# Moving the layer-0 attention terms into the edge-count loop, with a separate iota semaphore, a coarser edge sample and a stricter ring wait

A Trainium2 kernel in raw Bass, reviewed for correctness before it was run.

## The reference

~~~python
import numpy as np
import jax
import jax.numpy as jnp
def _softmax(x, axis=-1):
    return jax.nn.softmax(x, axis=axis)
def _gelu(x):
    return jax.nn.gelu(x, approximate=True)
def _silu(x):
    return jax.nn.silu(x)
def _sigmoid(x):
    return jax.nn.sigmoid(x)
def _layernorm(x, axis=-1, eps=1e-05):
    m = jnp.mean(x, axis=axis, keepdims=True)
    v = jnp.var(x, axis=axis, keepdims=True)
    return (x - m) / jnp.sqrt(v + eps)
def _scatter_add(tgt, idx, src, axis=0):
    return tgt.at[idx].add(src)
def _segment_sum(src, seg, n):
    return jax.ops.segment_sum(src, seg, n)
kernel_name = 'mk_gnn_preln_d2_gnn_r32_e39a25'
def setup_inputs(seed: int=0):
    np.random.seed(seed)
    _w = jnp.asarray
    def _rec_inputs():
        import jax
        import jax.numpy as jnp
        _gk = jax.random.key(seed)
        x = -0.000202 + 1 * jax.random.normal(jax.random.fold_in(_gk, 1), (3125, 128), jnp.float32)
        _s = jax.random.randint(jax.random.fold_in(_gk, 2), (50000,), 0, 3125, jnp.int32)
        _d = jax.random.randint(jax.random.fold_in(_gk, 3), (50000,), 0, 3125, jnp.int32)
        _loop = jnp.arange(3125, dtype=jnp.int32)
        src = jnp.concatenate([_s, _d, _loop])
        dst = jnp.concatenate([_d, _s, _loop])
        _o = jnp.argsort(dst, stable=True)
        src = src[_o]
        dst = dst[_o]
        edge_attr_64 = -5.16925e-05 + 1.00005 * jax.random.normal(jax.random.fold_in(_gk, 11), (103125, 64), jnp.float32)
        return (x, src, dst, edge_attr_64)
    x, src, dst, edge_attr_64 = _rec_inputs()
    def _L0_gnn_setup():
        import jax, jax.numpy as jnp
        import numpy as np
        NEG_SLOPE = 0.2
        def gat_layer(x, src, dst, W, a_src, a_dst, b, n_nodes):
            h = x @ W
            s = h @ a_src
            d = h @ a_dst
            e = jax.nn.leaky_relu(s[src] + d[dst], NEG_SLOPE)
            m = jax.ops.segment_max(e, dst, num_segments=n_nodes)
            m = jnp.where(jnp.isfinite(m), m, 0.0)
            ex = jnp.exp(e - m[dst])
            z = jax.ops.segment_sum(ex, dst, num_segments=n_nodes)
            alpha = ex / z[dst]
            out = jax.ops.segment_sum(alpha[:, None] * h[src], dst, num_segments=n_nodes)
            return out + b
        key = jax.random.key(seed)
        ks = jax.random.split(key, 12)
        N, E, F_IN, F_OUT = (50000, 25000, 128, 128)
        H = 2 * F_OUT
        x = jax.random.normal(ks[0], (N, F_IN), dtype=jnp.float32)
        edge_index = jax.random.randint(ks[1], (2, E), 0, N, dtype=jnp.int64)
        glorot = lambda k, shape: jax.random.uniform(k, shape, jnp.float32, -1.0, 1.0) * jnp.sqrt(6.0 / sum(shape))
        return {'x': x, 'edge_index': edge_index, 'W1': glorot(ks[2], (F_IN, H)), 'a_src1': glorot(ks[3], (H,)) * 0.1, 'a_dst1': glorot(ks[4], (H,)) * 0.1, 'b1': jnp.zeros((H,), jnp.float32), 'W2': glorot(ks[5], (H, F_OUT)), 'a_src2': glorot(ks[6], (F_OUT,)) * 0.1, 'a_dst2': glorot(ks[7], (F_OUT,)) * 0.1, 'b2': jnp.zeros((F_OUT,), jnp.float32)}
    _L0_gnn_all = _L0_gnn_setup()
    _L0_gnn_in = {k: v for k, v in _L0_gnn_all.items() if k in ('W1', 'a_src1', 'a_dst1', 'b1', 'W2', 'a_src2', 'a_dst2', 'b2')}
    del _L0_gnn_all
    def _L1_gnn_setup():
        import jax, jax.numpy as jnp
        import numpy as np
        NEG_SLOPE = 0.2
        key = jax.random.key(seed)
        ks = jax.random.split(key, 10)
        N, E, D, ED = (3125, 50000, 128, 64)
        x = jax.random.normal(ks[0], (N, D), dtype=jnp.float32)
        edge_index = jax.random.randint(ks[1], (2, E), 0, N, dtype=jnp.int32)
        edge_attr = jax.random.normal(ks[2], (E, ED), dtype=jnp.float32)
        s = 1.0 / np.sqrt(D)
        W = jax.random.normal(ks[3], (D, D), dtype=jnp.float32) * s
        att_src = jax.random.normal(ks[4], (D,), dtype=jnp.float32) * s
        att_dst = jax.random.normal(ks[5], (D,), dtype=jnp.float32) * s
        bias = jnp.zeros((D,), dtype=jnp.float32)
        We = jax.random.normal(ks[6], (ED, D), dtype=jnp.float32) / np.sqrt(ED)
        be = jnp.zeros((D,), dtype=jnp.float32)
        return {'x': x, 'edge_index': edge_index, 'edge_attr': edge_attr, 'W': W, 'att_src': att_src, 'att_dst': att_dst, 'bias': bias, 'We': We, 'be': be}
    _L1_gnn_all = _L1_gnn_setup()
    _L1_gnn_in = {k: v for k, v in _L1_gnn_all.items() if k in ('W', 'att_src', 'att_dst', 'bias', 'We', 'be')}
    del _L1_gnn_all
    return {'x': x, 'src': src, 'dst': dst, 'edge_attr_64': edge_attr_64, 'L0_gnn_W1': _L0_gnn_in['W1'], 'L0_gnn_a_src1': _L0_gnn_in['a_src1'], 'L0_gnn_a_dst1': _L0_gnn_in['a_dst1'], 'L0_gnn_b1': _L0_gnn_in['b1'], 'L0_gnn_W2': _L0_gnn_in['W2'], 'L0_gnn_a_src2': _L0_gnn_in['a_src2'], 'L0_gnn_a_dst2': _L0_gnn_in['a_dst2'], 'L0_gnn_b2': _L0_gnn_in['b2'], 'L1_gnn_W': _L1_gnn_in['W'], 'L1_gnn_att_src': _L1_gnn_in['att_src'], 'L1_gnn_att_dst': _L1_gnn_in['att_dst'], 'L1_gnn_bias': _L1_gnn_in['bias'], 'L1_gnn_We': _L1_gnn_in['We'], 'L1_gnn_be': _L1_gnn_in['be']}
def reference(x, src, dst, edge_attr_64, L0_gnn_W1, L0_gnn_a_src1, L0_gnn_a_dst1, L0_gnn_b1, L0_gnn_W2, L0_gnn_a_src2, L0_gnn_a_dst2, L0_gnn_b2, L1_gnn_W, L1_gnn_att_src, L1_gnn_att_dst, L1_gnn_bias, L1_gnn_We, L1_gnn_be):
    import jax
    import jax.numpy as jnp
    def _L0_gnn_ref(x, edge_index, W1, a_src1, a_dst1, b1, W2, a_src2, a_dst2, b2):
        import jax, jax.numpy as jnp
        import numpy as np
        NEG_SLOPE = 0.2
        def gat_layer(x, src, dst, W, a_src, a_dst, b, n_nodes):
            h = x @ W
            s = h @ a_src
            d = h @ a_dst
            e = jax.nn.leaky_relu(s[src] + d[dst], NEG_SLOPE)
            m = jax.ops.segment_max(e, dst, num_segments=n_nodes)
            m = jnp.where(jnp.isfinite(m), m, 0.0)
            ex = jnp.exp(e - m[dst])
            z = jax.ops.segment_sum(ex, dst, num_segments=n_nodes)
            alpha = ex / z[dst]
            out = jax.ops.segment_sum(alpha[:, None] * h[src], dst, num_segments=n_nodes)
            return out + b
        n_nodes = x.shape[0]
        loops = jnp.arange(n_nodes, dtype=edge_index.dtype)
        src = jnp.concatenate([edge_index[0], loops])
        dst = jnp.concatenate([edge_index[1], loops])
        h = gat_layer(x, src, dst, W1, a_src1, a_dst1, b1, n_nodes)
        h = jax.nn.relu(h)
        return gat_layer(h, src, dst, W2, a_src2, a_dst2, b2, n_nodes)
    def _L1_gnn_ref(x, edge_index, edge_attr, W, att_src, att_dst, bias, We, be):
        import jax, jax.numpy as jnp
        import numpy as np
        NEG_SLOPE = 0.2
        N = x.shape[0]
        edge_feat = edge_attr @ We + be
        h = x @ W
        loop = jnp.arange(N, dtype=edge_index.dtype)
        src = jnp.concatenate([edge_index[0], loop])
        dst = jnp.concatenate([edge_index[1], loop])
        a_s = h @ att_src
        a_d = h @ att_dst
        e = jax.nn.leaky_relu(a_s[src] + a_d[dst], NEG_SLOPE)
        seg_max = jax.ops.segment_max(e, dst, num_segments=N)
        e = jnp.exp(e - seg_max[dst])
        denom = jax.ops.segment_sum(e, dst, num_segments=N)
        alpha = e / (denom[dst] + 1e-16)
        out = jax.ops.segment_sum(h[src] * alpha[:, None], dst, num_segments=N)
        return out + bias
    edge_index = jnp.stack([src, dst])
    h = jnp.maximum(_layernorm(x, axis=-1), 0.0)
    x = x + _L0_gnn_ref(h, edge_index, L0_gnn_W1, L0_gnn_a_src1, L0_gnn_a_dst1, L0_gnn_b1, L0_gnn_W2, L0_gnn_a_src2, L0_gnn_a_dst2, L0_gnn_b2)
    h = jnp.maximum(_layernorm(x, axis=-1), 0.0)
    x = x + _L1_gnn_ref(h, edge_index, edge_attr_64, L1_gnn_W, L1_gnn_att_src, L1_gnn_att_dst, L1_gnn_bias, L1_gnn_We, L1_gnn_be)
    return x
_drawn_inputs = setup_inputs
def setup_inputs(seed=0):
    import zlib
    import numpy as np
    out = dict(_drawn_inputs(seed))
    spreads = {'L0_gnn_b1': (0.0, 0.1),
     'L0_gnn_b2': (0.0, 0.1),
     'L1_gnn_bias': (0.0, 0.1),
     'L1_gnn_be': (0.0, 0.1)}
    factors = {'L0_gnn_a_src1': 29.265,
     'L0_gnn_a_dst1': 64.0,
     'L0_gnn_a_src2': 64.0,
     'L0_gnn_a_dst2': 200.0,
     'L1_gnn_att_dst': 52.179}
    for name, (base, spread) in spreads.items():
        noise = np.random.default_rng([zlib.crc32(name.encode()), seed]).standard_normal(out[name].shape)
        drawn = base * np.exp(spread * noise) if base else spread * noise
        out[name] = jnp.asarray(drawn.astype(out[name].dtype))
    for name, factor in factors.items():
        out[name] = (out[name] * factor).astype(out[name].dtype)
    return out
~~~

## The kernel before

This version passed the check below.

Parts that the change does not touch are left out, as marked.

~~~python
from contextlib import ExitStack
import concourse.bass as bass
from concourse import mybir
def gat_stack_kernel(nc, x, edges, W1, a_src1, a_dst1, b1, W2, a_src2, a_dst2, b2,
                     W3, a_src3, a_dst3, b3, out):
    fp32, bf16 = mybir.dt.float32, mybir.dt.bfloat16
    i32, u8 = mybir.dt.int32, mybir.dt.uint8
    ALU, ACT, AX = mybir.AluOpType, mybir.ActivationFunctionType, mybir.AxisListType
    MAX_OVER_PARTITIONS = bass.bass_isa.ReduceOp.max
    N, D = x.shape
    E = edges.shape[0]
    H1 = W1.shape[1]
    KH = H1 // 128
    P = 125
    T = N // P
    WQ = 5
    NW = N // WQ
    WC = T * WQ
    WG = NW // P
    TW = P // WQ
    SLOTS = 256
    REAL = SLOTS - WQ
    KC = SLOTS // 128
    EP = E // P
    SAMPLE = 25
    NS = EP // SAMPLE
    CAP = 254
    CT = 5
    NC = T // CT
    CD = CT * P
    CW = CD // WQ
    RING = 5
    HW = D + 1
    AW = D + 2
    EX = EP + T
    U = 10
    EPS, SLOPE = 1e-5, 0.2
    SPAN_LIMIT = 110.0
    MAGIC = 12582912.0
    assert T * P == N and NW * WQ == N and WG * P == NW and EP * P == E and NS * SAMPLE == EP
    assert EX % U == 0 and WC == P
    x_v = x.rearrange("(t p) f -> p t f", p=P)
    out_v = out.rearrange("(t p) f -> p t f", p=P)
    rest_d = nc.dram_tensor("count_rest", (P, T, N), fp32).ap()
    ctx = ExitStack()
    with ctx:
        def sb(name, shape, dt=fp32):
            return ctx.enter_context(nc.sbuf_tensor(name, shape, dt))
        def sem(name):
            return ctx.enter_context(nc.semaphore(name))
        C = sb("C", [P, NW * WC], u8)
        C4 = C[:, :].rearrange("p (w t q) -> p w t q", t=T, q=WQ)
        xr = sb("xr", [P, T, D])
        hA = sb("hA", [P, T, HW])
        hB = sb("hB", [128, T * HW])
        hB3 = hB[0:P, :].rearrange("p (t f) -> p t f", f=HW)
        iota_t = hB[:, 0:P * TW * KC // 2].bitcast(bf16).rearrange("p (c n) -> p c n", c=P)
        scratch = sb("scratch", [128, 2 * P * TW * KC])
        edge_sb = sb("edge_sb", [P, EP, 2], i32)
        gathered = sb("gathered", [P, WG, SLOTS * 2], i32)
# ... lines 61 to 123 left out
        NSL = WG * SLOTS
# ... lines 125 to 127 left out
        OH = P * TW * KC
# ... lines 129 to 131 left out
        g_at = 6 * EX
        g_iota = scratch[0:P, g_at:g_at + WQ * WC]
        g_plane = scratch[0:P, g_at + 640:g_at + 640 + WQ * WC]
        g_hot = scratch[0:P, g_at + 1280:g_at + 1280 + U * 3 * P].bitcast(bf16).rearrange(
            "p (u k c) -> p u k c", u=U, k=6)
        ringA = [scratch[0:P, i * CD:(i + 1) * CD] for i in range(RING)]
        ringB = [scratch[0:P, (RING + i) * CD:(RING + i + 1) * CD] for i in range(RING)]
        at = 2 * RING * CD
        top_a = scratch[0:P, at:at + CD]
        rest_sb = scratch[0:P, at + CD:at + 2 * CD]
# ... lines 142 to 149 left out
        at += CD
        h1T = scratch[:, at:at + KH * CD].rearrange("p (k n) -> p k n", k=KH)
        assert at + KH * CD <= 2 * OH and g_at + 1280 + U * 3 * P <= 2 * OH and NS * NW <= 4 * OH
        ps = ctx.enter_context(nc.psum_tensor("ps", [128, 8 * 512], fp32))
        def tiles(at, n=CT, width=P, rows=P):
            return ps[0:rows, at:at + 128 * n].rearrange("p (t c) -> p t c", c=128)[:, :, 0:width]
        def acc_at(t):
            return 512 * (t // 3) + HW * (t % 3)
        ROWU, ROWV, WORK = 1024, 1024 + 128 * CT, 2560
        def new_at(t):
            return WORK + 512 * (t // 3) + AW * (t % 3)
        acc3 = [ps[0:P, 0:3 * HW].rearrange("p (t f) -> p t f", f=HW),
                ps[0:P, 512:512 + 2 * HW].rearrange("p (t f) -> p t f", f=HW)]
        new3 = [ps[0:P, WORK:WORK + 3 * AW].rearrange("p (t f) -> p t f", f=AW),
                ps[0:P, WORK + 512:WORK + 512 + 2 * AW].rearrange("p (t f) -> p t f", f=AW)]
        PREP, VEC, AB0, CNT, COV = 2560, 2048, 3200, 3584, 3648
        HALF = [(0, (TW + 1) // 2, 0), ((TW + 1) // 2, TW, 2048)]
        edges_in = sem("edges_in")
        x_in = sem("x_in")
        weights_in = sem("weights_in")
        consts = sem("consts")
        dve_consts = sem("dve_consts")
        samples_ok = sem("samples_ok")
        before_ok = sem("before_ok")
        before_sum = sem("before_sum")
        start_lin = sem("start_lin")
        starts_ok = sem("starts_ok")
        gather_in = sem("gather_in")
        keys_lin = sem("keys_lin")
        keys_ok = sem("keys_ok")
        covered_sum = sem("covered_sum")
        flag_ok = sem("flag_ok")
        keys_T = sem("keys_T")
        keys_sb = sem("keys_sb")
        prep_T = sem("prep_T")
        prep_sb = sem("prep_sb")
        prep_v = sem("prep_v")
        prep_done = sem("prep_done")
        hots_ok = sem("hots_ok")
        half_ok = [sem("half0_ok"), sem("half1_ok")]
        half_out = [sem("half0_out"), sem("half1_out")]
        ones_col = sem("ones_col")
        gen_lin = sem("gen_lin")
# ... lines 193 to 226 left out
        p_ready = sem("p_ready")
        pe_done = sem("pe_done")
        top_done = sem("top_done")
        top_T = sem("top_T")
# ... lines 231 to 236 left out
        feat_sb = sem("feat_sb")
        h1_ps = sem("h1_ps")
        h1_sb = sem("h1_sb")
        new_ps = sem("new_ps")
        new_sb = sem("new_sb")
        res_lin = sem("res_lin")
        x2_ready = sem("x2_ready")
        g_ready = sem("g_ready")
        y_ready = sem("y_ready")
        out_done = sem("out_done")
        rest_in = sem("rest_in")
        rest_e = sem("rest_e")
        rest_mx = sem("rest_mx")
        rest_p = sem("rest_p")
        rest_pe = sem("rest_pe")
        N_WEIGHTS, N_CONSTS = 15, 7
        TOPS_IN = [17, 12, 16]
        TOP_PE = [18, 13, 17]
        M_AT = [(19, 20, 20, 21), (15, 16, 17, 18), (18, 19, 20, 21)]
        ROWS_PE = [22, 20, 22]
        Z_AT = (4, 5, 6)
        STATS = (11, 12)
        POST_PE = [(8, 11, 14), (16, None, 20), (None, None, None)]
        POST_ACT = [(13, 16, 19), (18, 21, 24), (None, None, None)]
        LAYERS = 3
        h_of = [hA[:, :, :], hB3, hA[:, :, :]]
        new_of = [hB3, hA[:, :, :], None]
        def step_no(L, c, s):
            return (L * NC + c) * T + s
        block = ctx.enter_context(nc.Block())
        @block.sync
        def _(sp):
# ... lines 269 to 273 left out
            for k in range(KH):
                sp.dma_start(b1c[:, k:k + 1], b1[128 * k:128 * (k + 1)].unsqueeze(1)).then_inc(weights_in, 16)
            for i, a in enumerate((a_src1, a_dst1)):
                for k in range(KH):
                    sp.dma_start(av1[:, k, i:i + 1], a[128 * k:128 * (k + 1)].unsqueeze(1)).then_inc(weights_in, 16)
            for v, pair in ((av2, (a_src2, a_dst2)), (av3, (a_src3, a_dst3))):
                for i, a in enumerate(pair):
                    sp.dma_start(v[:, i:i + 1], a.unsqueeze(1)).then_inc(weights_in, 16)
            sp.dma_start(b2r[:, :], b2.unsqueeze(0).broadcast_to([P, D])).then_inc(weights_in, 16)
            sp.dma_start(b3r[:, :], b3.unsqueeze(0).broadcast_to([P, D])).then_inc(weights_in, 16)
            sp.wait_ge(flag_ok, 1)
            with sp.If(sp.value_load(general[0:1, 0:1], min_val=0, max_val=1)):
                with sp.Fori(0, P) as b:
                    first = sp.snap(b * WQ * WQ)
# ... lines 288 to 290 left out
            def rest_loads(L, c):
                with sp.If(sp.value_load(general[0:1, 0:1], min_val=0, max_val=1)):
                    sp.wait_ge(gen_stored, 16 * P)
                    with sp.Fori(0, T) as s:
                        tile, first = sp.snap(s + 0), sp.snap(c * CD)
                        sp.wait_ge(rest_pe, step_no(L, c, s))
                        sp.wait_ge(counts_done, 1)
                        sp.dma_start(rest_sb, rest_d[:, bass.ds(tile, 1), bass.ds(first, CD)].rearrange(
                            "p t d -> p (t d)")).then_inc(rest_in, 16)
            def store(c):
                sp.wait_ge(y_ready, c + 1)
                sp.dma_start(out_v[:, bass.ds(c * CT, CT), :], xr[:, bass.ds(c * CT, CT), :]).then_inc(out_done, 16)
            for L in range(LAYERS - 1):
                with sp.Fori(0, NC) as c:
                    rest_loads(L, c)
            for c in range(NC):
# ... lines 307 to 309 left out
            store(NC - 1)
            sp.wait_ge(out_done, 16 * NC)
        @block.gpsimd
        def _(pool):
            g = nc.gpsimd
            g.iota(win_dst, [[WQ, NW]], 0, channel_multiplier=0,
                   allow_small_or_imprecise_dtypes=True).then_inc(consts, 1)
            g.iota(win_base[:, :], [[WQ * P, WG]], 0, channel_multiplier=WQ,
                   allow_small_or_imprecise_dtypes=True).then_inc(consts, 1)
            g.iota(gath4[:, :, REAL:SLOTS, :], [[WQ * P, WG], [1, WQ], [0, 2]], 0,
                   channel_multiplier=WQ).then_inc(consts, 1)
            g.memset(ident[:, :], 1.0).then_inc(consts, 1)
            pool.wait_ge(consts, 4)
            g.affine_select(out=ident[:, :], in_=ident[:, :], compare_op=ALU.is_equal, fill=0.0, base=0,
                            pattern=[[-1, 128]], channel_multiplier=1).then_inc(consts, 1)
            g.iota(iota_t, [[1, P], [0, TW * KC]], 0, channel_multiplier=0,
                   allow_small_or_imprecise_dtypes=True).then_inc(consts, 1)
            g.memset(neghalf[:, :], -0.5).then_inc(consts, 1)
            pool.wait_ge(consts, N_CONSTS)
            pool.wait_ge(starts_ok, 1)
            for i in range(WG):
                g.indirect_dma_start(gathered[:, i, 0:2 * REAL], None, edges,
                                     bass.IndirectOffsetOnAxis(ap=start_i[:, i:i + 1], axis=0)
                                     ).then_inc(gather_in, 16)
            def norm_scalars(var, mean, r, nb, half, n):
                g.tensor_scalar(r, var, EPS, None, ALU.add).then_inc(ln_pool, 1)
                pool.wait_ge(ln_pool, n + 1)
                g.tensor_tensor(r, r, half, ALU.pow).then_inc(ln_pool, 1)
                g.tensor_scalar(nb, mean, -1.0, None, ALU.mult).then_inc(ln_pool, 1)
                pool.wait_ge(ln_pool, n + 3)
                g.tensor_tensor(nb, nb, r, ALU.mult).then_inc(ln_ready, 1)
            pool.wait_ge(ln_stats, 1)
            norm_scalars(mv[:, :, 1], mv[:, :, 0], rstd[:, :], nbias[:, :], neghalf[:, :], 0)
            pool.wait_ge(hots_ok, T)
            g.memset(hB3[:, :, D:HW], 1.0).then_inc(ones_col, 1)
# ... lines 345 to 365 left out
            def post(L, c):
# ... lines 367 to 374 left out
                else:
                    residual(L, c, b3r, y_ready)
            pool.wait_ge(weights_in, 16 * N_WEIGHTS)
            for L in range(LAYERS):
                extremes(L)
# ... lines 380 to 382 left out
        def _(dve):
# ... lines 384 to 390 left out
            dve.wait_ge(samples_ok, 1)
            dve.wait_ge(consts, N_CONSTS)
            for k in range(NS):
                v.tensor_scalar(before[:, k, :], win_dst, sampled[:, k:k + 1], None,
# ... lines 395 to 408 left out
            last.then_inc(ln_stats, 1)
            v.memset(hA[:, :, D:HW], 1.0).then_inc(dve_consts, 1)
            dve.wait_ge(gather_in, 16 * WG)
            src, dst = gath4[:, :, :, 0], gath4[:, :, :, 1]
# ... lines 413 to 416 left out
            v.tensor_scalar(k_hi, k_hi, MAGIC, MAGIC, ALU.add, ALU.subtract).then_inc(keys_lin, 1)
            dve.wait_ge(keys_lin, 2)
            v.tensor_scalar(k_in, k_dl, 0.0, None, ALU.is_ge).then_inc(keys_lin, 1)
            dve.wait_ge(keys_lin, 3)
            v.scalar_tensor_tensor(k_lo, k_hi, -float(P), src, ALU.mult, ALU.add).then_inc(keys_lin, 1)
            dve.wait_ge(keys_lin, 4)
            v.scalar_tensor_tensor(k_ok, k_dl, float(WQ - 1), k_in, ALU.is_le, ALU.mult).then_inc(keys_lin, 1)
            v.scalar_tensor_tensor(k_hi, k_hi, float(WQ), k_dl, ALU.mult, ALU.add).then_inc(keys_lin, 1)
            dve.wait_ge(keys_lin, 7)
            v.scalar_tensor_tensor(k_hi, k_hi, 1.0, k_ok, ALU.add, ALU.mult).then_inc(keys_ok, 1)
            v.tensor_reduce(covered[:, :], k_ok, AX.XY, ALU.add).then_inc(keys_ok, 1)
            dve.wait_ge(covered_sum, 1)
            v.tensor_scalar(covers[:, :], ps[0:P, COV:COV + 1], float(E + N), None, ALU.is_equal)
            v.tensor_scalar(general[0:1, 0:1], ps[0:1, COV:COV + 1], float(E + N), None,
                            ALU.not_equal).then_inc(flag_ok, 1)
            dve.wait_ge(keys_sb, 1)
            def one_hots(t, i, behind):
                if behind:
                    dve.wait_ge(half_ok[1], t - 1)
                for hot, key in ((hot_lo[i], key_lo), (hot_col[i], key_col)):
                    keys = key[:, bass.ds(t * TW, TW), :].rearrange("p w k -> p (w k)")
                    last = v.tensor_tensor(hot, keys.unsqueeze(1).broadcast_to([128, P, TW * KC]), iota_t,
                                           ALU.is_equal)
                last.then_inc(hots_ok, 1)
            one_hots(0, 0, False)
            one_hots(1, 1, False)
            with dve.Fori(2, T - 1, 2) as t:
                one_hots(t, 0, True)
                one_hots(t + 1, 1, True)
            one_hots(T - 1, 0, True)
            dve.wait_ge(half_out[0], T)
            dve.wait_ge(half_out[1], T)
            dve.wait_ge(flag_ok, 1)
            with dve.If(dve.value_load(general[0:1, 0:1], min_val=0, max_val=1)):
# ... lines 451 to 476 left out
                HAND = EX // U
                with dve.Fori(0, P) as b:
# ... lines 479 to 495 left out
                    last.then_inc(gen_plane, 1)
                    v.tensor_scalar(g_shift, g_shift, -float(WQ * WC), None, ALU.add).then_inc(gen_out, 1)
                    dve.wait_ge(gen_out, b + 1)
                dve.wait_ge(gen_stored, 16 * P)
            v.memset(rz[:, :], 0.0).then_inc(counts_done, 1)
            def scalars(L):
                a, b = ab[L][:, :, 0], ab[L][:, :, 1]
                dve.wait_ge(ab_ready, L + 1)
                v.tensor_scalar(a_neg[:, :], a, -1.0, None, ALU.mult).then_inc(ext_lin, 1)
                v.tensor_reduce(ext[:, 0:1], a, AX.X, ALU.max)
# ... lines 506 to 539 left out
            def top_step(L, c, s):
# ... lines 541 to 546 left out
                else:
                    dve.wait_ge(top_done, step_no(L, c, s))
                    v.scalar_tensor_tensor(top, counts, a_unit[:, s:s + 1], top, ALU.min,
                                           ALU.max).then_inc(top_done, 1)
            def top_rows(L, c, first, part):
                n = L * NC + c
                tc = bass.ds(c * CT, CT)
                if part == 0:
                    dve.wait_ge(top_T, n + 1)
                    v.tensor_reduce(mu[:, :], tiles(WORK), AX.X, ALU.max).then_inc(top_max, 1)
                elif part == 1:
                    dve.wait_ge(top_max, n + 1)
# ... lines 559 to 564 left out
                else:
# ... lines 566 to 568 left out
                    dve.wait_ge(m_lin, 3 * n + 2)
                    v.tensor_tensor(e_top[:, :], ab[L][:, tc, 1], m_top[:, :], ALU.subtract).then_inc(m_lin, 1)
                    v.scalar_tensor_tensor(uv[:, 1, :], ab[L][:, tc, 1], SLOPE, m_top[:, :], ALU.mult,
                                           ALU.subtract)
# ... lines 573 to 608 left out
            def rest_steps(L, c):
                with dve.If(dve.value_load(general[0:1, 0:1], min_val=0, max_val=1)):
                    with dve.Fori(0, T) as s:
                        dve.wait_ge(rest_e, step_no(L, c, s) + 1)
                        v.tensor_tensor(ringB[RING - 1], ringA[RING - 1], ringB[RING - 1], ALU.max).then_inc(rest_mx, 1)
                        dve.wait_ge(rest_mx, step_no(L, c, s) + 1)
                        dve.wait_ge(rest_in, 16 * (step_no(L, c, s) + 1))
                        v.scalar_tensor_tensor(ringA[RING - 1], ringB[RING - 1], 2.0, rest_sb, ALU.min,
                                               ALU.mult).then_inc(rest_p, 1)
            def chunk(L, c, first, last_chunk, two_exps):
                k = 0
                for s in range(T):
                    n = step_no(L, c, s)
                    A, B = ringA[s % RING], ringB[s % RING]
# ... lines 623 to 650 left out
                    if s == RING - 1 and two_exps:
                        rest_steps(L, c)
            def layer(L, two_exps):
                chunk(L, 0, True, False, two_exps)
                with dve.Fori(1, NC - 1) as c:
                    chunk(L, c, False, False, two_exps)
                chunk(L, NC - 1, False, True, two_exps)
            for L in range(LAYERS):
# ... lines 659 to 663 left out
                for part in range(4):
                    top_rows(L, 0, True, part)
                dve.wait_ge(mode_ready, L + 1)
                dve.wait_ge(floor_ready, L + 1)
                with dve.If(dve.value_load(careful[0:1, 0:1], min_val=0, max_val=1)):
                    layer(L, True)
                with dve.Else():
                    layer(L, False)
                for part in range(3):
# ... lines 673 to 678 left out
        def _(act):
            a_ = nc.scalar
            act.wait_ge(prep_T, 1)
            a_.activation(w1T[:, :, :], ps[:, PREP:PREP + KH * 128].rearrange("p (k f) -> p k f", k=KH), ACT.Copy)
            a_.activation(w2T[:, :, :], ps[:, PREP + 256:PREP + 512].rearrange("p (k f) -> p k f", k=KH), ACT.Copy)
            a_.activation(w3T[:, :], ps[:, PREP + 512:PREP + 640], ACT.Copy).then_inc(prep_sb, 1)
            act.wait_ge(prep_v, 1)
            a_.activation(w1v[:, :], ps[:, VEC:VEC + 2], ACT.Copy)
            for k in range(KH):
                a_.activation(w2[:, k, D:AW], ps[:, VEC + 2 + 2 * k:VEC + 4 + 2 * k], ACT.Copy)
            a_.activation(w3[:, D:AW], ps[:, VEC + 6:VEC + 8], ACT.Copy).then_inc(prep_done, 1)
            act.wait_ge(before_sum, 1)
            act.wait_ge(ln_ready, 1)
            for t in range(T):
                last = a_.activation(hA[:, t, 0:D], xr[:, t, :], ACT.Relu, bias=nbias[:, t:t + 1],
                                     scale=rstd[:, t:t + 1])
            last.then_inc(g0_ready, 1)
            for c in range(NC):
                act.wait_ge(g0_T, c + 1)
                if c:
                    act.wait_ge(ab0_ps, c)
                a_.activation(featT0[:, :].rearrange("p (t n) -> p t n", n=P), tiles(0, rows=D),
                              ACT.Copy).then_inc(g0_sb, 1)
            act.wait_ge(ab0_ps, NC)
            a_.activation(ab[0][:, :, :], ps[0:P, AB0:AB0 + 2 * T].rearrange("p (t i) -> p t i", i=2),
                          ACT.Copy).then_inc(ab_ready, 1)
            act.wait_ge(keys_T, 1)
            for k in range(KC):
                a_.activation(key_lo[:, :, k].rearrange("p (g w) -> p g w", g=WG),
                              tiles(128 * WG * k, WG, rows=128), ACT.Copy)
            for k in range(KC):
                last = a_.activation(key_col[:, :, k].rearrange("p (g w) -> p g w", g=WG),
                                     tiles(128 * WG * (KC + k), WG, rows=128), ACT.Copy, bias=-1.0)
            last.then_inc(keys_sb, 1)
            with act.Fori(0, T) as t:
                for i, (w0, w1_, at_) in enumerate(HALF):
                    act.wait_ge(half_ok[i], t + 1)
                    a_.activation(C[:, bass.ds((t * TW + w0) * WC, (w1_ - w0) * WC)].rearrange(
                        "p (w c) -> p w c", c=WC), tiles(at_, w1_ - w0), ACT.Copy).then_inc(half_out[i], 1)
            def exps(A, B, a, al, out_sem):
                a_.activation(A.rearrange("p (t n) -> p t n", n=P), tiles(ROWU), ACT.Exp, bias=a)
                a_.activation(B.rearrange("p (t n) -> p t n", n=P), tiles(ROWV), ACT.Exp,
                              bias=al).then_inc(out_sem, 1)
            def rest_steps(L, c):
                act.wait_ge(flag_ok, 1)
                with act.If(act.value_load(general[0:1, 0:1], min_val=0, max_val=1)):
                    act.wait_ge(pe_done, step_no(L, c, RING))
                    with act.Fori(0, T) as s:
                        act.wait_ge(rest_pe, step_no(L, c, s))
                        one = bass.ds(s, 1)
                        exps(ringA[RING - 1], ringB[RING - 1], ab[L][:, one, 0], a_leak[:, one], rest_e)
            def move_sums(L, c):
                n = L * NC + c
                act.wait_ge(pe_done, step_no(L, c, T))
                act.wait_ge(raw_used, n)
                for i, (t0, t1) in enumerate(((0, 3), (3, CT))):
                    last = a_.activation(raw[:, t0:t1, :], acc3[i], ACT.Copy)
                last.then_inc(raw_ready, 1)
            def copy_featT(L, c):
                act.wait_ge(feat_T, L * NC + c + 1)
                a_.activation(featT.rearrange("p (t n) -> p t n", n=P), tiles(WORK, rows=D),
                              ACT.Copy).then_inc(feat_sb, 1)
            def hidden(c):
                act.wait_ge(h1_ps, c + 1)
                for k in range(KH):
                    last = a_.activation(h1T[:, k, :].rearrange("p (t n) -> p t n", n=P),
                                         tiles(WORK + 128 * CT * k, rows=128), ACT.Relu, bias=b1c[:, k:k + 1])
                last.then_inc(h1_sb, 1)
            def new_features(L, c):
                act.wait_ge(new_ps, L * NC + c + 1)
                if L == 0:
                    act.wait_ge(ones_col, 1)
                for i, (t0, t1) in enumerate(((0, 3), (3, CT))):
                    tc = bass.ds(c * CT + t0, t1 - t0)
                    a_.activation(new_of[L][:, tc, 0:D], new3[i][:, :, 0:D], ACT.Copy)
                    last = a_.activation(ab[L + 1][:, tc, :], new3[i][:, :, D:AW], ACT.Copy)
                last.then_inc(new_sb, 1)
            def normalise(c):
                act.wait_ge(ln_ready, c + 2)
                act.wait_ge(feat_T, NC + c)
                for t in range(CT):
                    one = bass.ds(c * CT + t, 1)
                    last = a_.activation(gn[:, t, :], xr[:, one, :].rearrange("p o f -> p (o f)"), ACT.Relu,
                                         bias=nbias[:, t:t + 1], scale=rstd[:, t:t + 1])
                last.then_inc(g_ready, 1)
            def chunk(L, c, first, two_exps):
                tc = bass.ds(c * CT, CT)
                for s in range(T):
                    if s == 0:
                        act.wait_ge(rows_ready, L * NC + c + 1)
                    if not (L == 0 and first and s < RING):
                        act.wait_ge(pe_done, step_no(L, c, s) - (RING - 1))
                    A = ringA[s % RING]
                    if two_exps:
                        exps(A, ringB[s % RING], ab[L][:, s, 0:1], a_leak[:, s:s + 1], e_ready)
                    else:
                        a_.activation(A.rearrange("p (t n) -> p t n", n=P), tiles(ROWU), ACT.Exp,
                                      bias=ab[L][:, s, 0:1]).then_inc(e_ready, 1)
                    if s == 0:
                        act.wait_ge(back_ready, L * NC + c + 1)
                        a_.activation(kappa[:, tc], back[:, :], ACT.Exp).then_inc(kappa_ready, 1)
                    if not first:
                        if s == RING - 2:
                            move_sums(L, c - 1)
                        if s == POST_ACT[L][0]:
                            if L == 1:
                                normalise(c - 1)
# ... lines 786 to 792 left out
                        if s == POST_ACT[L][2]:
                            new_features(L, c - 1)
                    if s == RING - 1 and two_exps:
                        rest_steps(L, c)
            def layer(L, two_exps):
                chunk(L, 0, True, two_exps)
                with act.Fori(1, NC) as c:
                    chunk(L, c, False, two_exps)
            for L in range(LAYERS):
                act.wait_ge(shift_ready, L + 1)
                a_.activation(floor[:, :], ab[L][:, :, 0], ACT.Exp, bias=shift[:, :],
                              scale=SLOPE).then_inc(floor_ready, 1)
                act.wait_ge(counts_done, 1)
# ... lines 806 to 817 left out
                if L < 2:
                    new_features(L, NC - 1)
                    act.wait_ge(new_sb, (L + 1) * NC)
                    act.sem_inc(ab_ready, 1)
        @block.tensor
        def _(pe):
            mm, tr = nc.tensor.matmul, nc.tensor.transpose
            pe.wait_ge(dve_consts, 1)
            for k in range(NS):
                pe.wait_ge(before_ok, k + 1)
                for g in range(WG):
                    last = mm(ps[0:P, CNT + g:CNT + g + 1], before[:, k, P * g:P * (g + 1)], ones_b[:, :],
                              start=(k == 0 and g == 0), stop=(k == NS - 1), skip_group_check=True)
            last.then_inc(before_sum, 1)
            pe.wait_ge(weights_in, 16 * N_WEIGHTS)
            pe.wait_ge(consts, N_CONSTS)
            for k in range(KH):
                tr(ps[:, PREP + 128 * k:PREP + 128 * (k + 1)], w1[:, 128 * k:128 * (k + 1)], ident[:, :])
            for k in range(KH):
                tr(ps[:, PREP + 256 + 128 * k:PREP + 384 + 128 * k], w2[:, k, 0:D], ident[:, :])
            tr(ps[:, PREP + 512:PREP + 640], w3[:, 0:D], ident[:, :]).then_inc(prep_T, 1)
            pe.wait_ge(prep_sb, 1)
            for k in range(KH):
                mm(ps[:, VEC:VEC + 2], w1T[:, k, :], av1[:, k, :], start=(k == 0), stop=(k == KH - 1))
            for k in range(KH):
                mm(ps[:, VEC + 2 + 2 * k:VEC + 4 + 2 * k], w2T[:, k, :], av2[:, :], start=True, stop=True)
            mm(ps[:, VEC + 6:VEC + 8], w3T[:, :], av3[:, :], start=True, stop=True).then_inc(prep_v, 1)
            pe.wait_ge(g0_ready, 1)
            pe.wait_ge(prep_done, 1)
            for c in range(NC):
                if c:
                    pe.wait_ge(g0_sb, c)
                for t in range(CT):
                    last = tr(ps[0:D, 128 * t:128 * t + P], hA[:, c * CT + t, 0:D], ident[0:P, 0:P])
                last.then_inc(g0_T, 1)
                pe.wait_ge(g0_sb, c + 1)
                for t in range(CT):
                    n = AB0 + 2 * (c * CT + t)
                    last = mm(ps[0:P, n:n + 2], featT0[:, P * t:P * (t + 1)], w1v[:, :], start=True, stop=True)
                last.then_inc(ab0_ps, 1)
            pe.wait_ge(keys_ok, 2)
            for i, key in enumerate((k_lo, k_hi)):
                for k in range(KC):
                    for g in range(WG):
                        n = 128 * (WG * (KC * i + k) + g)
                        last = tr(ps[0:128, n:n + P], key[:, g, 128 * k:128 * (k + 1)], ident[0:P, 0:P])
            last.then_inc(keys_T, 1)
            mm(ps[0:P, COV:COV + 1], ones_f[:, :], covered[:, :], start=True, stop=True).then_inc(covered_sum, 1)
            def count(t, i):
                pe.wait_ge(hots_ok, t + 1)
                for j, (w0, w1_, at_) in enumerate(HALF):
                    pe.wait_ge(half_out[j], t)
                    for w in range(w0, w1_):
                        o = at_ + 128 * (w - w0)
                        for k in range(KC):
                            last = mm(ps[0:P, o:o + WC], hot_lo[i][:, :, KC * w + k], hot_col[i][:, :, KC * w + k],
                                      start=(k == 0), stop=(k == KC - 1))
                    last.then_inc(half_ok[j], 1)
            pe.wait_ge(keys_sb, 1)
            with pe.Fori(0, T - 1, 2) as t:
                count(t, 0)
                count(t + 1, 1)
            count(T - 1, 0)
            pe.wait_ge(flag_ok, 1)
            with pe.If(pe.value_load(general[0:1, 0:1], min_val=0, max_val=1)):
                HAND = EX // U
                pe.wait_ge(half_out[0], T)
                pe.wait_ge(half_out[1], T)
                with pe.Fori(0, P) as b:
                    pe.wait_ge(gen_out, b)
                    mm(ps[0:P, 0:512], zeros[:, 0:P], zeros[:, 0:512], start=True, stop=False)
                    mm(ps[0:P, 512:512 + P], zeros[:, 0:P], zeros[:, 0:P], start=True, stop=False)
                    with pe.Fori(0, HAND) as i:
                        pe.wait_ge(gen_hots, b * HAND + i + 1)
                        for u in range(U):
                            for w in range(WQ):
                                last = mm(ps[0:P, 128 * w:128 * w + WC], g_hot[:, u, 0, :], g_hot[:, u, 1 + w, :],
                                          start=False, stop=False, skip_group_check=True)
                        last.then_inc(gen_mm, 1)
                    mm(ps[0:P, 0:512], zeros[:, 0:P], zeros[:, 0:512], start=False, stop=True)
                    mm(ps[0:P, 512:512 + P], zeros[:, 0:P], zeros[:, 0:P], start=False,
                       stop=True).then_inc(gen_sum, 1)
            def top_transpose(L, c, first):
                n = L * NC + c
                pe.wait_ge(top_done, step_no(L, c, T))
                if not (L == 0 and first):
                    pe.wait_ge(top_max, n)
                for t in range(CT):
                    last = tr(ps[0:P, WORK + 128 * t:WORK + 128 * t + P], top_a[:, P * t:P * (t + 1)],
                              ident[0:P, 0:P])
                last.then_inc(top_T, 1)
            def rows(L, c, first, two_exps):
                n = L * NC + c
                pe.wait_ge(uv_ready, n + 1)
                if not (L == 0 and first):
                    pe.wait_ge(e_ready, step_no(L, c, 0))
                for i, at_ in enumerate((ROWU, ROWV) if two_exps else (ROWU,)):
                    for t in range(CT):
# ... lines 916 to 923 left out
            def rest_steps(L, c):
                with pe.If(pe.value_load(general[0:1, 0:1], min_val=0, max_val=1)):
                    with pe.Fori(0, T) as s:
                        pe.wait_ge(rest_p, step_no(L, c, s) + 1)
                        products(L, ringA[RING - 1], h_of[L][:, bass.ds(s, 1), :].rearrange("p o f -> p (o f)"),
                                 rest_pe, False)
            def feat_transposes(L, c, source, ready, n, tops=None):
                pe.wait_ge(ready, n)
                pe.wait_ge(top_max, L * NC + (c if tops is None else tops) + 1)
                for t in range(CT):
                    last = tr(ps[0:D, WORK + 128 * t:WORK + 128 * t + P], source[:, t, :], ident[0:P, 0:P])
# ... lines 935 to 943 left out
            def new_features(L, c):
# ... lines 945 to 956 left out
                last.then_inc(new_ps, 1)
            def chunk(L, c, first, last_chunk, two_exps):
                if not (L == 0 and first):
                    pe.wait_ge(raw_ready, L * NC + c)
                for at_, n in ((0, 3 * HW), (512, 2 * HW)):
                    mm(ps[0:P, at_:at_ + n], zeros[:, 0:P], zeros[:, 0:n], start=True, stop=False)
                for s in range(T):
                    pe.wait_ge(p_ready, step_no(L, c, s) + 1)
                    products(L, ringA[s % RING], h_of[L][:, s, :], pe_done, s == T - 1)
                    if s == RING - 1 and two_exps:
# ... lines 967 to 982 left out
                    if s == ROWS_PE[L] and not last_chunk:
                        rows(L, c + 1, False, two_exps)
            def layer(L, two_exps):
                rows(L, 0, True, two_exps)
                chunk(L, 0, True, False, two_exps)
# ... lines 988 to 1006 left out
def kernel(**inputs):
# ... lines 1008 to 1023 left out
    aps = {n: nc.dram_tensor("in_" + n, a.shape, mb.dt.from_np(a.dtype), kind="ExternalInput").ap()
           for n, a in arrays.items()}
    out = nc.dram_tensor("out", inputs["x"].shape, mb.dt.float32, kind="ExternalOutput").ap()
# ... lines 1027 to 1030 left out
~~~

## The change

The change shortens the prologue. The first layer's feature transposes and attention terms no longer run before the key stage; they run in five slices between groups of five count tiles, in PSUM columns the counts leave free. The large `iota_t` gets its own semaphore, so early waiters on `consts` no longer wait for it, and `SAMPLE` rises from 25 to 33 so that fewer sample comparisons are needed. The ACT wait before ring slot 4 is written again is tightened by one step in the two-exponential path, so that it also covers the rest products.

~~~diff
--- before.py
+++ after.py
@@ -21,9 +21,9 @@
     SLOTS = 256
     REAL = SLOTS - WQ
     KC = SLOTS // 128
     EP = E // P
-    SAMPLE = 25
+    SAMPLE = 33
     NS = EP // SAMPLE
     CAP = 254
     CT = 5
     NC = T // CT
@@ -161,14 +161,16 @@
         acc3 = [ps[0:P, 0:3 * HW].rearrange("p (t f) -> p t f", f=HW),
                 ps[0:P, 512:512 + 2 * HW].rearrange("p (t f) -> p t f", f=HW)]
         new3 = [ps[0:P, WORK:WORK + 3 * AW].rearrange("p (t f) -> p t f", f=AW),
                 ps[0:P, WORK + 512:WORK + 512 + 2 * AW].rearrange("p (t f) -> p t f", f=AW)]
-        PREP, VEC, AB0, CNT, COV = 2560, 2048, 3200, 3584, 3648
+        PREP, VEC, AB0, CNT, COV = 2560, 2048, 1792, 3584, 3648
+        G0T = [3584 + 128 * t for t in range(4)] + [1664]
         HALF = [(0, (TW + 1) // 2, 0), ((TW + 1) // 2, TW, 2048)]
         edges_in = sem("edges_in")
         x_in = sem("x_in")
         weights_in = sem("weights_in")
         consts = sem("consts")
+        iota_ready = sem("iota_ready")
         dve_consts = sem("dve_consts")
         samples_ok = sem("samples_ok")
         before_ok = sem("before_ok")
         before_sum = sem("before_sum")
@@ -248,9 +250,9 @@
         rest_e = sem("rest_e")
         rest_mx = sem("rest_mx")
         rest_p = sem("rest_p")
         rest_pe = sem("rest_pe")
-        N_WEIGHTS, N_CONSTS = 15, 7
+        N_WEIGHTS, N_CONSTS = 15, 6
         TOPS_IN = [17, 12, 16]
         TOP_PE = [18, 13, 17]
         M_AT = [(19, 20, 20, 21), (15, 16, 17, 18), (18, 19, 20, 21)]
         ROWS_PE = [22, 20, 22]
@@ -321,11 +323,11 @@
             g.memset(ident[:, :], 1.0).then_inc(consts, 1)
             pool.wait_ge(consts, 4)
             g.affine_select(out=ident[:, :], in_=ident[:, :], compare_op=ALU.is_equal, fill=0.0, base=0,
                             pattern=[[-1, 128]], channel_multiplier=1).then_inc(consts, 1)
+            g.memset(neghalf[:, :], -0.5).then_inc(consts, 1)
             g.iota(iota_t, [[1, P], [0, TW * KC]], 0, channel_multiplier=0,
-                   allow_small_or_imprecise_dtypes=True).then_inc(consts, 1)
-            g.memset(neghalf[:, :], -0.5).then_inc(consts, 1)
+                   allow_small_or_imprecise_dtypes=True).then_inc(iota_ready, 1)
             pool.wait_ge(consts, N_CONSTS)
             pool.wait_ge(starts_ok, 1)
             for i in range(WG):
                 g.indirect_dma_start(gathered[:, i, 0:2 * REAL], None, edges,
@@ -428,8 +430,9 @@
             dve.wait_ge(covered_sum, 1)
             v.tensor_scalar(covers[:, :], ps[0:P, COV:COV + 1], float(E + N), None, ALU.is_equal)
             v.tensor_scalar(general[0:1, 0:1], ps[0:1, COV:COV + 1], float(E + N), None,
                             ALU.not_equal).then_inc(flag_ok, 1)
+            dve.wait_ge(iota_ready, 1)
             dve.wait_ge(keys_sb, 1)
             def one_hots(t, i, behind):
                 if behind:
                     dve.wait_ge(half_ok[1], t - 1)
@@ -692,30 +695,30 @@
             for t in range(T):
                 last = a_.activation(hA[:, t, 0:D], xr[:, t, :], ACT.Relu, bias=nbias[:, t:t + 1],
                                      scale=rstd[:, t:t + 1])
             last.then_inc(g0_ready, 1)
-            for c in range(NC):
-                act.wait_ge(g0_T, c + 1)
-                if c:
-                    act.wait_ge(ab0_ps, c)
-                a_.activation(featT0[:, :].rearrange("p (t n) -> p t n", n=P), tiles(0, rows=D),
-                              ACT.Copy).then_inc(g0_sb, 1)
-            act.wait_ge(ab0_ps, NC)
-            a_.activation(ab[0][:, :, :], ps[0:P, AB0:AB0 + 2 * T].rearrange("p (t i) -> p t i", i=2),
-                          ACT.Copy).then_inc(ab_ready, 1)
             act.wait_ge(keys_T, 1)
             for k in range(KC):
                 a_.activation(key_lo[:, :, k].rearrange("p (g w) -> p g w", g=WG),
                               tiles(128 * WG * k, WG, rows=128), ACT.Copy)
             for k in range(KC):
                 last = a_.activation(key_col[:, :, k].rearrange("p (g w) -> p g w", g=WG),
                                      tiles(128 * WG * (KC + k), WG, rows=128), ACT.Copy, bias=-1.0)
             last.then_inc(keys_sb, 1)
-            with act.Fori(0, T) as t:
-                for i, (w0, w1_, at_) in enumerate(HALF):
-                    act.wait_ge(half_ok[i], t + 1)
-                    a_.activation(C[:, bass.ds((t * TW + w0) * WC, (w1_ - w0) * WC)].rearrange(
-                        "p (w c) -> p w c", c=WC), tiles(at_, w1_ - w0), ACT.Copy).then_inc(half_out[i], 1)
+            for c in range(NC):
+                with act.Fori(c * CT, (c + 1) * CT) as t:
+                    for i, (w0, w1_, at_) in enumerate(HALF):
+                        act.wait_ge(half_ok[i], t + 1)
+                        a_.activation(C[:, bass.ds((t * TW + w0) * WC, (w1_ - w0) * WC)].rearrange(
+                            "p (w c) -> p w c", c=WC), tiles(at_, w1_ - w0), ACT.Copy).then_inc(half_out[i], 1)
+                act.wait_ge(g0_T, c + 1)
+                if c:
+                    act.wait_ge(ab0_ps, c)
+                a_.activation(featT0[:, 0:4 * P].rearrange("p (t n) -> p t n", n=P), tiles(G0T[0], 4, rows=D), ACT.Copy)
+                a_.activation(featT0[:, 4 * P:CT * P], ps[0:D, G0T[4]:G0T[4] + P], ACT.Copy).then_inc(g0_sb, 1)
+            act.wait_ge(ab0_ps, NC)
+            a_.activation(ab[0][:, :, :], ps[0:P, AB0:AB0 + 2 * T].rearrange("p (t i) -> p t i", i=2),
+                          ACT.Copy).then_inc(ab_ready, 1)
             def exps(A, B, a, al, out_sem):
                 a_.activation(A.rearrange("p (t n) -> p t n", n=P), tiles(ROWU), ACT.Exp, bias=a)
                 a_.activation(B.rearrange("p (t n) -> p t n", n=P), tiles(ROWV), ACT.Exp,
                               bias=al).then_inc(out_sem, 1)
@@ -766,9 +769,10 @@
                 for s in range(T):
                     if s == 0:
                         act.wait_ge(rows_ready, L * NC + c + 1)
                     if not (L == 0 and first and s < RING):
-                        act.wait_ge(pe_done, step_no(L, c, s) - (RING - 1))
+                        behind = RING - 2 if two_exps and s == 2 * RING - 1 else RING - 1
+                        act.wait_ge(pe_done, step_no(L, c, s) - behind)
                     A = ringA[s % RING]
                     if two_exps:
                         exps(A, ringB[s % RING], ab[L][:, s, 0:1], a_leak[:, s:s + 1], e_ready)
                     else:
@@ -841,21 +845,9 @@
                 mm(ps[:, VEC:VEC + 2], w1T[:, k, :], av1[:, k, :], start=(k == 0), stop=(k == KH - 1))
             for k in range(KH):
                 mm(ps[:, VEC + 2 + 2 * k:VEC + 4 + 2 * k], w2T[:, k, :], av2[:, :], start=True, stop=True)
             mm(ps[:, VEC + 6:VEC + 8], w3T[:, :], av3[:, :], start=True, stop=True).then_inc(prep_v, 1)
-            pe.wait_ge(g0_ready, 1)
             pe.wait_ge(prep_done, 1)
-            for c in range(NC):
-                if c:
-                    pe.wait_ge(g0_sb, c)
-                for t in range(CT):
-                    last = tr(ps[0:D, 128 * t:128 * t + P], hA[:, c * CT + t, 0:D], ident[0:P, 0:P])
-                last.then_inc(g0_T, 1)
-                pe.wait_ge(g0_sb, c + 1)
-                for t in range(CT):
-                    n = AB0 + 2 * (c * CT + t)
-                    last = mm(ps[0:P, n:n + 2], featT0[:, P * t:P * (t + 1)], w1v[:, :], start=True, stop=True)
-                last.then_inc(ab0_ps, 1)
             pe.wait_ge(keys_ok, 2)
             for i, key in enumerate((k_lo, k_hi)):
                 for k in range(KC):
                     for g in range(WG):
@@ -872,13 +864,26 @@
                         for k in range(KC):
                             last = mm(ps[0:P, o:o + WC], hot_lo[i][:, :, KC * w + k], hot_col[i][:, :, KC * w + k],
                                       start=(k == 0), stop=(k == KC - 1))
                     last.then_inc(half_ok[j], 1)
+            def attention_terms(c):
+                for t in range(CT):
+                    n = AB0 + 2 * (c * CT + t)
+                    last = mm(ps[0:P, n:n + 2], featT0[:, P * t:P * (t + 1)], w1v[:, :], start=True, stop=True)
+                last.then_inc(ab0_ps, 1)
             pe.wait_ge(keys_sb, 1)
-            with pe.Fori(0, T - 1, 2) as t:
-                count(t, 0)
-                count(t + 1, 1)
-            count(T - 1, 0)
+            pe.wait_ge(g0_ready, 1)
+            for c in range(NC):
+                with pe.Fori(c * CT, (c + 1) * CT - 1, 2) as t:
+                    count(t, c % 2)
+                    count(t + 1, 1 - c % 2)
+                count((c + 1) * CT - 1, c % 2)
+                pe.wait_ge(half_out[0], (c + 1) * CT)
+                for t in range(CT):
+                    last = tr(ps[0:D, G0T[t]:G0T[t] + P], hA[:, c * CT + t, 0:D], ident[0:P, 0:P])
+                last.then_inc(g0_T, 1)
+                pe.wait_ge(g0_sb, c + 1)
+                attention_terms(c)
             pe.wait_ge(flag_ok, 1)
             with pe.If(pe.value_load(general[0:1, 0:1], min_val=0, max_val=1)):
                 HAND = EX // U
                 pe.wait_ge(half_out[0], T)
~~~

## The check

The check is the build for the chip, then a run in the instruction-level simulator with its race detector on. The run must end, and the outputs must be finite and agree with the reference within bounds. The ways it can end:

A. it passes
B. a data race: two accesses to the same memory (SBUF, PSUM or DRAM) that nothing orders, a PSUM bank conflict among them
C. a semaphore race: a wait that different increments can meet, or an increment or clear that is not ordered with a wait and can change what the wait sees
D. deadlock or hang: instructions wait on each other for ever, whether the build finds the cycle, the simulator stops, or the run times out
E. NaN or inf turns up in an output or on the way
F. wrong values: finite, but they differ from the reference by more than the check allows
G. a read of memory that was never written or still holds another tile's data, or an access out of bounds
H. the build refuses the kernel: no space, an operand or instruction that the hardware rules do not allow, or a check of the builder such as low-precision accumulation
I. the chip stops the program with an error

## The review, before the run

**PSUM columns.** Half 0 of the counts has 13 windows, columns 0–1663 (banks 0–3). Half 1 has 12 windows, 2048–3583 (banks 4–6). `G0T` puts four tiles at 3584–4092 (bank 7) and one at 1664–1788. `AB0` covers 1792–1841. Nothing crosses a bank. Bank 3 is now shared by count window 12, `G0T[4]` and `AB0`.

**Bank 3.**
- Before the transposes, PE runs `pe.wait_ge(half_out[0], (c + 1) * CT)`, so ACT has finished its last half-0 copy. ACT may still be reading half 1, in banks 4–6.
- `attention_terms(c)` follows `pe.wait_ge(g0_sb, c + 1)`, so ACT's read of `G0T[4]` is over.
- ACT next reads half 0 only after a later `half_ok[0]`, which follows the AB0 matmuls in PE order.
- Each AB0 matmul is a complete start/stop group. Later starts in the bank clear written-bits but leave the data, so AB0 survives until the final copy.
- `ROWV` later overwrites AB0 in the two-exponential path. `rows` waits for `uv_ready`, which follows `ab_ready`, which follows ACT's copy.

**Bank 7.** `G0T[0]` overwrites `COV` at 3648. DVE reads COV for `covers` and `general` before its first `one_hots`. PE's first transposes follow a wait for `hots_ok` at 5. DVE completes in order, so both reads are over.

**Key stage.** Key transposes write columns 0–2559, including VEC. The `prep_done` wait remains in front of them. Counting waits for `keys_sb`. No AB0 or G0T value exists yet.

**Handshake counts.** `g0_T`, `g0_sb` and `ab0_ps` each get five increments. In slice c, PE needs ACT to finish half 0 of tile 5c+4, then `g0_sb`. ACT needs `half_ok[1]` at 5c+5 (already given), `g0_T` at c+1 and `ab0_ps` at c. No cycle. `featT0` is rewritten only after `ab0_ps` reaches c.

**Hot-buffer parity.** DVE uses buffer t mod 2. PE starts slice c at 5c with index c % 2: 0→0, 5→1, 10→0, 15→1, 20→0. The tail tile 5c+4 has the same parity. The `Fori` covers 5c to 5c+3, so all 25 tiles are counted once. ACT's five loops cover 0–24.

**Constants.** Increments are three iotas, the ident memset, affine_select and the neghalf memset: 6, matching `N_CONSTS`. The one-hots, the visible users of `iota_t`, now follow `dve.wait_ge(iota_ready, 1)`. Pool's later write into hB waits for `hots_ok` at T.

**ab_ready arrives later.** DVE first needs it in `scalars(0)`, after counting. Nothing visible before the counts waits on it.

**SAMPLE.** EP = 825 = 25·33, so the assertion holds; NS·NW = 15625 ≤ 25000. A window holds 5 loops plus about 160 edges with spread near 12.6, so the largest of 625 is about 205. Adding up to 33 of slack gives about 238, below REAL = 251. A miss would select the general path, not corrupt the result.

**Ring wait.** At s = 9 with two exponentials, ACT now waits for product 5, which PE issues after the rest products on slot 4. Product 5 needs only the step-5 exponentials, issued earlier. The general branch already needs product 4 before ACT moves past step 4, so DVE does not run its products several steps behind.

**Shapes.** Four tiles `[128, 4, 125]` go into `featT0[:, 0:500]` and one `[128, 125]` into the rest. Both fit.

**Least trust.** `featT0` now lives during counting, when the four hot buffers (4·6250 bf16) fill all of `scratch`. Its definition is left out. It is written `featT0[:, :]`, as the separate SBUF tensors are, while unsliced views such as `featT` and `top_a` carry no subscript. It is therefore most likely a tensor of its own. The omitted start computation, presumably written in terms of SAMPLE, comes next.

A 85%, B 5%, C 1%, D 3%, E 1%, F 3%, G 1%, H 1%, I 0%

Forecast: A.

## The result

The version passed the check.

## An earlier try

An earlier version of this change failed with a data race:

~~~text
PsumBankConflict: PSUM bank conflict (core 0): PE WRITE(ps) and the earlier Activation READ(ps) both use PSUM bank 4, partitions 0-31, and nothing orders them: the earlier instruction is Activation instruction #7 and engine PE is only synchronized with Activation instructions through #3. Two engines may not access one 2048-byte PSUM bank within the same 32-partition quadrant at the same time, reads included and whether or not their bytes overlap (here partitions 0-127 on Activation and 0-127 on PE): the bank is one single-ported RAM per partition and the hardware does not arbitrate. On trn2 the NEFF runs to completion and NRT reports TRAINIUM_NC_ERROR_TYPE_PSUM_COLLISION (NRT_EXEC_COMPLETED_WITH_ERR, code 1004), a colliding read can return corrupted data and a colliding Activation or DVE write is mostly dropped; measured for every pairing of a PE write, an Activation read or write and a DVE read or write in one block, clean across quadrants and across banks. Order the two with a semaphore wait, or put them on different banks. (neuron-cc's scheduler fences such pairs, in a pass concourse does not run; Tile serializes the accesses to each PSUM bank.)
[cut]
~~~

From that version to this one:

~~~diff
--- before.py
+++ after.py
@@ -840,18 +840,19 @@
             for k in range(KH):
                 tr(ps[:, PREP + 256 + 128 * k:PREP + 384 + 128 * k], w2[:, k, 0:D], ident[:, :])
             tr(ps[:, PREP + 512:PREP + 640], w3[:, 0:D], ident[:, :]).then_inc(prep_T, 1)
             pe.wait_ge(prep_sb, 1)
             for k in range(KH):
                 mm(ps[:, VEC:VEC + 2], w1T[:, k, :], av1[:, k, :], start=(k == 0), stop=(k == KH - 1))
             for k in range(KH):
                 mm(ps[:, VEC + 2 + 2 * k:VEC + 4 + 2 * k], w2T[:, k, :], av2[:, :], start=True, stop=True)
             mm(ps[:, VEC + 6:VEC + 8], w3T[:, :], av3[:, :], start=True, stop=True).then_inc(prep_v, 1)
+            pe.wait_ge(prep_done, 1)
             pe.wait_ge(keys_ok, 2)
             for i, key in enumerate((k_lo, k_hi)):
                 for k in range(KC):
                     for g in range(WG):
                         n = 128 * (WG * (KC * i + k) + g)
                         last = tr(ps[0:128, n:n + P], key[:, g, 128 * k:128 * (k + 1)], ident[0:P, 0:P])
             last.then_inc(keys_T, 1)
             mm(ps[0:P, COV:COV + 1], ones_f[:, :], covered[:, :], start=True, stop=True).then_inc(covered_sum, 1)
             def count(t, i):
@@ -865,32 +866,29 @@
                                       start=(k == 0), stop=(k == KC - 1))
                     last.then_inc(half_ok[j], 1)
             def attention_terms(c):
                 for t in range(CT):
                     n = AB0 + 2 * (c * CT + t)
                     last = mm(ps[0:P, n:n + 2], featT0[:, P * t:P * (t + 1)], w1v[:, :], start=True, stop=True)
                 last.then_inc(ab0_ps, 1)
             pe.wait_ge(keys_sb, 1)
             pe.wait_ge(g0_ready, 1)
-            pe.wait_ge(prep_done, 1)
             for c in range(NC):
                 with pe.Fori(c * CT, (c + 1) * CT - 1, 2) as t:
                     count(t, c % 2)
                     count(t + 1, 1 - c % 2)
                 count((c + 1) * CT - 1, c % 2)
-                if c:
-                    pe.wait_ge(g0_sb, c)
-                    attention_terms(c - 1)
+                pe.wait_ge(half_out[0], (c + 1) * CT)
                 for t in range(CT):
                     last = tr(ps[0:D, G0T[t]:G0T[t] + P], hA[:, c * CT + t, 0:D], ident[0:P, 0:P])
                 last.then_inc(g0_T, 1)
-            pe.wait_ge(g0_sb, NC)
-            attention_terms(NC - 1)
+                pe.wait_ge(g0_sb, c + 1)
+                attention_terms(c)
             pe.wait_ge(flag_ok, 1)
             with pe.If(pe.value_load(general[0:1, 0:1], min_val=0, max_val=1)):
                 HAND = EX // U
                 pe.wait_ge(half_out[0], T)
                 pe.wait_ge(half_out[1], T)
                 with pe.Fori(0, P) as b:
                     pe.wait_ge(gen_out, b)
                     mm(ps[0:P, 0:512], zeros[:, 0:P], zeros[:, 0:512], start=True, stop=False)
                     mm(ps[0:P, 512:512 + P], zeros[:, 0:P], zeros[:, 0:P], start=True, stop=False)
~~~

## Which parts matter

Each of these was run through the same check:

- the change without its part at lines 252 to 327 (from `N_WEIGHTS, N_CONSTS = 15, 7`) of the kernel before: deadlocked ("DeadlockException: Deadlock detected! / simulate(): machine quiescent with 8 timeline(s) still parked — deadlock: /   core 0 I-12986: parked on SemWait { wait: SyncWait { sync_type: semaphore, id: 123, ant_name: Some("half0_ok"), wait_mode: sem_ge_reg, wait_value: None, wait_reg: Some("Activation_tmp_5701") }, receive_overhead_ns: 4 }")
- the change without its part at lines 713 to 770 (from `with act.Fori(0, T) as t:`) of the kernel before: deadlocked ("DeadlockException: Deadlock detected! / simulate(): machine quiescent with 28 timeline(s) still parked — deadlock: /   core 0 I-12759: parked on SemWait { wait: SyncWait { sync_type: semaphore, id: 124, ant_name: Some("half1_ok"), wait_mode: sem_ge_reg, wait_value: None, wait_reg: Some("DVE_DVE___fori_631_i_snap_634") }, receive_overhead_ns: 11 }")
- the change without its part at lines 845 to 880 (from `pe.wait_ge(g0_ready, 1)`) of the kernel before: deadlocked ("DeadlockException: Deadlock detected! / simulate(): machine quiescent with 51 timeline(s) still parked — deadlock: /   core 0 I-12445: parked on DeviceAcquire { device: Engine { engine: Pool, component: WAIT_STAGE }, role: OTHER, parts: DeviceParts { mask: 65535, mode: 0 } }")

## Why

**Bank 4, key transposes against VEC.** ACT's prologue copies are three (`w1T`, `w2T`, `w3T`, the last raising `prep_sb`), then `w1v`, two into `w2` (KH is 2) and one into `w3`. Counted from one, the last is the seventh. Copies four to seven read `VEC` at 2048, which is bank 4. The key transposes write within columns 0 to 2556, and those from n = 2048 on write bank 4.

The earlier try kept `pe.wait_ge(prep_done, 1)` only after `keys_sb`. Its message names bank 4, ACT #7 and PE synchronized through #3, which fits this count. Before the change, that wait stood with the block being moved and covered the key transposes too. The passing version has it again in front of `pe.wait_ge(keys_ok, 2)`.

**Bank 3, shared by three users.** Count window 12 is at 1536, `G0T[4]` at 1664 and `AB0` at 1792. Inside `count`, PE waits for `half_out[0]` only up to t, so ACT may still be reading half 0 of tile 5c+4 when that tile's count matmuls end. `pe.wait_ge(half_out[0], (c + 1) * CT)` closes that before the transposes. The earlier try lacked this line and put `attention_terms(c - 1)` at the same point. By reading, that was a second bank conflict. The printed message shows only bank 4, and this repair was not run alone.

Now `pe.wait_ge(g0_sb, c + 1)` stands before `attention_terms(c)`, so ACT has also left `G0T[4]`. ACT's next half-0 read needs a later `half_ok[0]`, which PE raises after those matmuls. The Trainium skill, "PSUM — Partial Sum Buffer", says that `first_mm` clears bits and not data, so stored attention terms survive later starts in the bank.

**Order of the handshake.** In PE order the counts of a slice come first, then `g0_T`, then the wait for `g0_sb`. In ACT order the copies of the same slice come first, then the wait for `g0_T`, then the `g0_sb` increment. The orders agree.

- Without the PE part, PE waits for `g0_sb` before it transposes the keys and raises `keys_T`, while ACT waits for `keys_T` before the copy that raises `g0_sb`. That run deadlocked. Its excerpt names a Pool wait stage, so the cycle is read from the code.
- Without the ACT part from the `Fori` on, no visible ACT line raises `g0_sb`. PE counts five tiles and then waits for it. DVE's `dve.wait_ge(half_ok[1], t - 1)` comes before its later one-hots and starves, which fits the parked `half1_ok`.

**Constants.** Six Pool instructions raise `consts`, and `N_CONSTS` is 6. Without the Pool part nothing raises `iota_ready`. DVE waits for it before its first `one_hots`, PE waits for `hots_ok` before counting, and ACT waits for `half0_ok`, which is the parked wait shown.

**Hot buffers.** `c % 2` is the parity of 5c, so PE reads the buffer that DVE filled. A fixed 0 would misread every odd slice (not run).

**What stays open.** In the two-exponential path the ring wait at s = 9 makes ACT wait for product 5, which PE issues after the rest products on slot 4. No run isolates it, and nothing shown says that this path or the general branch was taken. `SAMPLE = 33` divides 825, but it was not run alone, and a missed edge would select the general path. The pass itself settles that `featT0` did not clash with the hot buffers in this run.

## On a chip

A chip run would still have to show the time saved and the general branch, since no output shown says that branch ran or gives a time. The Trainium skill, "PSUM — Partial Sum Buffer", reports that two engines accessing one bank in the same 32-partition quadrant at the same time raise `PSUM_COLLISION` on trn2; this run's race detector found none, but nothing shown was run on a chip.

## The review in hindsight

The forecast was right. Two steps decided it. The first was "The `prep_done` wait remains in front of them", set beside the remark that the key transposes write columns "including VEC". That is exactly the ordering whose absence broke the earlier try. The second was the bank-3 walk, which named all three users and put the `half_out[0]` wait before the transposes.

The parity count 0, 1, 0, 1, 0 and the six `consts` increments were worked out with numbers. The handshake was also checked in both engines' order, and the pass bears that reading out.

The key stage was closed in four short sentences. They did not say that ACT's four VEC copies come after `prep_sb`, so that `prep_done` alone orders them. The ring-wait argument leans on the general branch working, which no run shows. Neither changes the answer. Suspicion of `featT0` was reasonable with its definition left out, and the pass removed it for this run.

## What to carry to other kernels

When a block of work moves later on one engine, list every wait inside it and ask what the code behind it relied on; a wait that leaves with the block can uncover a bank conflict elsewhere, as `prep_done` did. Compare PSUM users by 2 KiB bank and quadrant rather than by column, and wait for the reader's last copy before another tile goes into the same bank. When a handshake is moved, move both engines' halves and lay their orders side by side: moving only one half deadlocked here.
